# A change to a kernel

A Trainium2 kernel in raw Bass. Each change is traced through the code before it is run; then its result is given, and at the end why.

## The inputs

From the reference program:

~~~python
kernel_name = 'mk_adj_ffn_d4_adj_r2_3319c2'
~~~

The reference program's inputs, by name, type and shape:

~~~text
x: float32 [1354, 128]
adj: float32 [1354, 1354]
L0_gnn_W: float32 [128, 128]
L0_ffn_ln_w: float32 [128]
L0_ffn_ln_b: float32 [128]
L0_ffn_W: float32 [128, 128]
L0_ffn_b: float32 [128]
L1_gnn_W: float32 [128, 128]
L1_gnn_b: float32 [128]
L1_ffn_ln1_w: float32 [128]
L1_ffn_ln2_w: float32 [128]
L1_ffn_wq: float32 [128, 128]
L1_ffn_wk: float32 [64, 128]
L1_ffn_wv: float32 [64, 128]
L1_ffn_wo: float32 [128, 128]
L1_ffn_router_w: float32 [8, 128]
L1_ffn_w1: float32 [8, 341, 128]
L1_ffn_w2: float32 [8, 128, 341]
L1_ffn_w3: float32 [8, 341, 128]
L2_gnn_W: float32 [128]
L2_ffn_router_w1: float32 [128, 64]
L2_ffn_router_b1: float32 [64]
L2_ffn_router_w2: float32 [64, 6]
L2_ffn_router_b2: float32 [6]
L2_ffn_expert_w1: float32 [6, 128, 128]
L2_ffn_expert_b1: float32 [6, 128]
L2_ffn_expert_w2: float32 [6, 128, 128]
L2_ffn_expert_b2: float32 [6, 128]
L2_ffn_expert_w3: float32 [6, 128, 128]
L2_ffn_expert_b3: float32 [6, 128]
L3_gnn_W: float32 [128, 128]
L3_ffn_Wr: float32 [128, 8]
L3_ffn_br: float32 [8]
L3_ffn_W1: float32 [8, 128, 128]
L3_ffn_b1: float32 [8, 128]
L3_ffn_g1: float32 [8, 128]
L3_ffn_be1: float32 [8, 128]
L3_ffn_m1: float32 [8, 128]
L3_ffn_v1: float32 [8, 128]
L3_ffn_W2: float32 [8, 128, 128]
L3_ffn_b2: float32 [8, 128]
L3_ffn_g2: float32 [8, 128]
L3_ffn_be2: float32 [8, 128]
L3_ffn_m2: float32 [8, 128]
L3_ffn_v2: float32 [8, 128]
L3_ffn_Wo: float32 [8, 128, 128]
L3_ffn_bo: float32 [8, 128]
~~~

## The kernel

This version passes the check below. Parts that the changes do not touch are left out, as marked.

~~~python
from contextlib import ExitStack
import numpy as np
import concourse.bass as bass
from concourse import mybir
F32 = mybir.dt.float32
F32R = mybir.dt.float32r
ALU = mybir.AluOpType
ACT = mybir.ActivationFunctionType
AX = mybir.AxisListType
P = 128
T = 1354
NT = -(-T // P)
TP = NT * P
GROUPS = [range(4 * g, min(4 * g + 4, NT)) for g in range(-(-NT // 4))]
NG = len(GROUPS)
WIDTH = [P * len(g) for g in GROUPS]
COLS = [slice(512 * g, 512 * g + WIDTH[g]) for g in range(NG)]
FG = [range(3 * g, min(3 * g + 3, NT)) for g in range(-(-NT // 3))]
NF = len(FG)
FCOLS = [slice(P * g[0], P * (g[-1] + 1)) for g in FG]
EPS_LN = 1e-5
ITERS = 30
HID = 3 * P
EPS_RMS = 1e-6
EPS_BN = 1e-3
E1, E2, E3 = 8, 6, 8
MASKED = -1e30
GAIN = 100.0
HEADS, KV_HEADS, HD = 4, 2, 32
def tile(buf, t):
    return buf[:, t * P:(t + 1) * P]
def recurrent_slots(eng, slot):
    end = ITERS * NF
    def fixed(n):
        slot(lambda c: (n + c) % NF, lambda c: n + c + 1, lambda c: 0 <= n + c < end)
    for n in range(-NF, 0):
        fixed(n)
    with eng.Fori(0, ITERS - 1) as i:
        for k in range(NF):
            slot(lambda c: (k + c) % NF, lambda c: i * NF + (k + c + 1), lambda c: True)
    for n in range(end - NF, end):
        fixed(n)
class Unit:
    def __init__(self, n, at, expert, pair):
        self.n = n
        self.group = at % NG
        self.slot = at // NG % 2
        self.parity = at % 2
        self.expert = expert
        self.pair = pair
def expert_slots(eng, experts, lag, work):
    two = 2 * NG
    total = NG * experts
    def fixed(n):
        work(lambda c: Unit(n + c, n + c, (n + c) // NG, (n + c) // two) if 0 <= n + c < total else None)
    for n in range(two):
        fixed(n)
    with eng.Fori(0, experts // 2 - 2) as i:
        for k in range(two):
            work(lambda c: Unit(i * two + (two + k + c), k + c, i * 2 + (2 + (k + c) // NG), i + (1 + (k + c) // two)))
    for n in range(total - two, total + lag):
        fixed(n)
def wait_count(eng, semaphore, count):
    if not isinstance(count, int) or count > 0:
        eng.wait_ge(semaphore, count)
def build(nc, d, out, adj_lo_dram):
    ctx = ExitStack()
    with ctx:
        def sb(name, shape, dt=F32):
            return ctx.enter_context(nc.sbuf_tensor(name, shape, dt))
        def sem(name):
            return ctx.enter_context(nc.semaphore(name))
# ... lines 73 to 78 left out
        R = [sb(f"work{i}", [P, TP]) for i in range(5)]
        ident = sb("ident", [P, P])
# ... lines 81 to 108 left out
        lg = sb("lg", [P, NT, 8])
        probs = sb("probs", [P, NT, 8])
        first = sb("first", [P, NT, 8])
        second = sb("second", [P, NT, 8])
        score = sb("score", [P, NT, 8])
        wgt = sb("wgt", [P, NT, 8])
        descend = sb("descend", [P, 8])
        rt = sb("rt", [P, 6, NT])
        w_raw = R[0][:, 0:2 * HID]
        w_hi = [sb(f"w_hi{i}", [P, 2 * HID], F32R) for i in range(2)]
        w_lo = [sb(f"w_lo{i}", [P, 2 * HID], F32R) for i in range(2)]
        w2_both = sb("w2_both", [P, 2 * HID])
        w2 = [w2_both[:, HID * i:HID * (i + 1)] for i in range(2)]
        k_scratch = w2_both[0:64, :]
        wcol = [sb(f"wcol{i}", [P, NT]) for i in range(2)]
        pcol = [sb(f"pcol{i}", [P, 4]) for i in range(2)]
        par2 = sb("par2", [P, 4, 8])
        par3 = sb("par3", [P, 4, 8])
# ... lines 127 to 132 left out
        r2_b2 = sb("r2_b2", [P, 8])
# ... lines 134 to 136 left out
        r3_b = sb("r3_b", [P, 8])
        b3 = sb("b3", [8, 2, P])
# ... lines 139 to 151 left out
        PS = [ctx.enter_context(nc.psum_tensor(f"bank{b}", [P, 512], F32)) for b in range(8)]
# ... lines 153 to 180 left out
        s_xup = sem("x_updated")
# ... lines 182 to 220 left out
        s_e = sem("exp_ready")
        s_pv = sem("pv_done")
        s_y = sem("head_output_ready")
        s_yl = sem("head_sums_copied")
        s_wo = sem("attention_projected")
        s_x2 = sem("attention_residual")
        s_lgp = sem("router_product")
        s_lg = sem("logits_shifted")
        s_ex = sem("router_exp")
        s_wgt = sem("expert_weights_ready")
        s_hid = sem("router_hidden_product")
        s_hidc = sem("router_hidden_ready")
        s_m2 = sem("top2_difference")
        s_e2 = sem("top2_exp")
# ... lines 235 to 246 left out
        s_wtc = sem("weights_transposed_copied")
# ... lines 248 to 250 left out
        s_exp = [{k: sem(f"l{n}_{k}") for k in ("even_loaded", "odd_loaded", "w1_hi", "w1_lo", "product1", "hidden1", "product2", "hidden2",
                                                "product3", "column", "accumulated")} for n in (2, 3)]
# ... lines 253 to 257 left out
        QS = [adj_lo[:, h, :] for h in range(HEADS)]
        KS = [adj_lo[:, HEADS + v, :] for v in range(KV_HEADS)]
        QH, QL, KHL = (adj_lo[:, HEADS + KV_HEADS + n, :] for n in range(3))
        VA = R[0][:].rearrange("p (t v c) -> p t v c", v=KV_HEADS, c=2 * HD)
        PT = [R[1][:, 0:512], R[1][:, 512:1024], R[2][:, 0:512]]
        RL = R[2][:, 512:1024]
        YT = R[3]
        MT = R[4][:, 0:512].rearrange("p (t h c) -> p t h c", h=HEADS, c=HD)
        HB = [[R[1 + j][:, 512 * b:512 * b + 512] for j in range(3)] for b in range(2)]
        SB = [R[4][:, 512 * b:512 * b + 512] for b in range(2)]
# ... lines 268 to 270 left out
        def max_pieces(g, h):
            for t in GROUPS[g]:
                for c in range(g + 1):
                    yield t, 512 * c, (512 if c < g else (t - 4 * g + 1) * P), c
        def key_steps(g):
            for kt in range(GROUPS[g][-1] + 1):
                yield kt, max(0, kt - 4 * g) * P
        def keys_before(g, h):
            return sum(HEADS * len(list(key_steps(b))) for b in range(g)) + h * len(list(key_steps(g)))
# ... lines 280 to 322 left out
            def moe_up(e):
                sp.dma_start(w_raw.rearrange("p (a n) -> p a n", a=1), d["moe_w13"][:, bass.ds(e, 1), :]).then_inc(s_raw, 16)
            def moe_down(e, s):
                sp.dma_start(w2[s].rearrange("p (a n) -> p a n", a=1), d["moe_w2"][:, bass.ds(e, 1), :]).then_inc(s_w2[s], 16)
# ... lines 327 to 345 left out
                def load(e, s):
                    sp.dma_start(w2[s].rearrange("p (a n) -> p a n", a=1), d[src][:, bass.ds(e, 1), :]).then_inc(loaded[s], 16)
# ... lines 348 to 358 left out
        def _(pe):
# ... lines 360 to 375 left out
            def aggregate(q, self_loop):
                for g in range(NG):
                    pe.wait_ge(s_hi, NG * aggregate.calls + g + 1)
                    pe.wait_ge(s_lo, NG * aggregate.calls + g + 1)
                    if g < NG - 1:
                        for k in GROUPS[g]:
                            for c in range(NG):
                                tile_product(k, c, k == 0, False)
                            if self_loop:
                                self_product(k)
                for c in range(NG):
                    for k in GROUPS[-1]:
                        last = tile_product(k, c, False, k == NT - 1 and not (self_loop and c == NG - 1))
                    if self_loop and c == NG - 1:
                        for k in GROUPS[-1]:
                            last = self_product(k, stop=k == NT - 1)
                    last.then_inc(s_agg, 1)
                aggregate.calls += 1
            aggregate.calls = 0
            def tile_product(k, c, first, end):
                dst = PS[c][:, 0:WIDTH[c]]
                mm(dst, tile(split_hi, k), adj_hi[:, k, COLS[c]], start=first, stop=False)
                mm(dst, tile(split_hi, k), adj_lo[:, k, COLS[c]], start=False, stop=False)
                return mm(dst, tile(split_lo, k), adj_hi[:, k, COLS[c]], start=False, stop=end)
            def self_product(k, stop=False):
                dst = tile(PS[k // 4], k % 4)
                mm(dst, tile(split_hi, k), ident_r[:], start=False, stop=False)
                return mm(dst, tile(split_lo, k), ident_r[:], start=False, stop=stop)
            def mix(q, w):
                for g in range(NG):
                    pe.wait_ge(s_aggt, NG * q + g + 1)
                    for t in GROUPS[g]:
                        dst = tile(PS[3 + g], t % 4)
                        if w is None:
                            last = nc.tensor.transpose(dst, tile(R[1], t), ident[:])
                        else:
                            last = mm(dst, tile(R[1], t), gnn_w[:, w, :], start=True, stop=True)
                    last.then_inc(s_mix, 1)
# ... lines 414 to 433 left out
            def transpose_operand(n):
                for g in range(NG):
                    pe.wait_ge(s_tin, NG * n + g + 1)
                    for t in GROUPS[g]:
                        last = nc.tensor.transpose(tile(PS[g], t % 4), tile(R[0], t), ident[:])
                    last.then_inc(s_tt, 1)
            def three(dst, a_hi, a_lo, b_hi, b_lo, start=True, stop=True):
                mm(dst, a_hi, b_hi, start=start, stop=False)
                mm(dst, a_hi, b_lo, start=False, stop=False)
                return mm(dst, a_lo, b_hi, start=False, stop=stop)
# ... lines 444 to 465 left out
            def values(n, g, h, step, first_key, last_key):
                kt, o = step
                pe.wait_ge(s_e, n + 1)
                mm(PS[5 + (g * HEADS + h) % 2][0:2 * HD, o:WIDTH[g]], VA[:, kt, h // 2, :], PT[n % 3][:, 0:WIDTH[g] - o],
                   start=first_key, stop=last_key).then_inc(s_pv, 1)
# ... lines 471 to 543 left out
            expert_slots(pe, E1, 1, moe)
            pe.wait_ge(s_reload, 16 * (E1 - 1))
            pe.wait_ge(s_ma, NG * E1)
            aggregate(2, False)
            mix(2, None)
            def bias_term(n, experts):
                pe.wait_ge(s_wgt, n + 1)
                for g in range(NG):
                    for t in GROUPS[g]:
                        last = mm(PS[g][0:experts, (t % 4) * P:(t % 4 + 1) * P], wgt[:, t, 0:experts], ident[:], start=True, stop=True)
                    last.then_inc(s_wt, 1)
                for g in range(NG):
                    pe.wait_ge(s_wtc, NG * n + g + 1)
                    for t in GROUPS[g]:
                        last = mm(tile(PS[3 + g], t % 4), R[3][0:experts, t * P:(t + 1) * P], b3[0:experts, n, :], start=True, stop=True)
                    last.then_inc(s_b3, 1)
            def expert_layer(n, experts):
                sems = s_exp[n]
                def work(unit):
                    one, two, three_ = unit(0), unit(-1), unit(-2)
                    if one:
                        if one.group == 0:
                            pe.wait_ge(sems["w1_lo"], one.expert + 1)
                        three(PS[one.parity][:, 0:WIDTH[one.group]], w_hi[one.slot][:, 0:P], w_lo[one.slot][:, 0:P],
                              split_hi[:, COLS[one.group]], split_lo[:, COLS[one.group]]).then_inc(sems["product1"], 1)
                    if two:
                        pe.wait_ge(sems["hidden1"], two.n + 1)
                        mm(PS[2 + two.parity][:, 0:WIDTH[two.group]], w2[two.slot][:, P:2 * P], HB[two.parity][0][:, 0:WIDTH[two.group]],
                           start=True, stop=True).then_inc(sems["product2"], 1)
                    if three_:
                        pe.wait_ge(sems["hidden2"], three_.n + 1)
                        wait_count(pe, sems["accumulated"], three_.n - 1)
                        for t in GROUPS[three_.group]:
                            last = mm(tile(PS[4 + three_.parity], t % 4), tile(HB[three_.parity][1], t % 4), w2[three_.slot][:, 2 * P:3 * P],
                                      start=True, stop=True)
                        last.then_inc(sems["product3"], 1)
                expert_slots(pe, experts, 2, work)
            transpose_operand(2)
            pe.wait_ge(s_tlo, 3 * NG)
            pe.wait_ge(s_xup, 1)
            pe.wait_ge(s_wlo, 3)
            for g in range(NG):
                three(PS[3 + g][:, 0:WIDTH[g]], r2_hi[:], r2_lo[:], split_hi[:, COLS[g]], split_lo[:, COLS[g]]).then_inc(s_hid, 1)
            for t in range(NT):
                if t % 4 == 0:
                    pe.wait_ge(s_hidc, t // 4 + 1)
                last = mm(PS[6][:, t * 8:t * 8 + E2], R[1][0:64, t * P:(t + 1) * P], r2_w2[0:64, 0:E2], start=True, stop=True)
            last.then_inc(s_lgp, 1)
            bias_term(0, E2)
            pe.wait_ge(s_xup, 2)
            expert_layer(0, E2)
            pe.wait_ge(s_exp[0]["accumulated"], NG * E2)
            aggregate(3, False)
            mix(3, 2)
            transpose_operand(3)
            pe.wait_ge(s_tlo, 4 * NG)
            for t in range(NT):
                last = three(PS[6][:, t * 8:t * 8 + 8], tile(split_hi, t), tile(split_lo, t), r3_hi[:], r3_lo[:])
            last.then_inc(s_lgp, 1)
            bias_term(1, E3)
            pe.wait_ge(s_xup, 4)
            expert_layer(1, E3)
        @block.scalar
        def _(act):
            order = [0]
            def link(ins):
                order[0] += 1
                ins.then_inc(s_act, 1)
                act.wait_ge(s_act, order[0])
            for k in range(NT):
                act.wait_ge(s_adj[k % 4], 16 * (k // 4 + 1))
                nc.scalar.activation(adj_hi[:, k, :], R[k % 4][:], ACT.Copy).then_inc(s_adj_hi, 1)
            act.wait_ge(s_deg_row, 1)
            for g in range(NG):
                ins = nc.scalar.activation(R[4][0:1, COLS[g]], PS[g][0:1, 0:WIDTH[g]], ACT.Copy)
            ins.then_inc(s_deg_sb, 1)
            def hi_part(n):
                for g in range(NG):
                    act.wait_ge(s_feat, NG * n + g + 1)
                    nc.scalar.activation(split_hi[:, COLS[g]], R[0][:, COLS[g]], ACT.Copy).then_inc(s_hi, 1)
            def copy_aggregate(q):
                for g in range(NG):
                    act.wait_ge(s_agg, NG * q + g + 1)
                    if q == 2:
                        ins = nc.scalar.activation(R[1][:, COLS[g]], PS[g][:, 0:WIDTH[g]], ACT.Identity, scale=l2_scale[:, 0:1])
                    else:
                        ins = nc.scalar.activation(R[1][:, COLS[g]], PS[g][:, 0:WIDTH[g]], ACT.Copy)
                    ins.then_inc(s_aggt, 1)
# ... lines 632 to 658 left out
            def squares(n):
                for g in range(NG):
                    if n == 0:
                        act.wait_ge(s_xn, g + 1)
                    else:
                        act.wait_ge(s_x2, g + 1)
                    for t in GROUPS[g]:
                        ins = nc.scalar.activation(tile(R[1], t), tile(xn, t), ACT.Square, accum_out=ssq[:, t:t + 1])
                    ins.then_inc(s_sq3, 1)
            def operand_hi(n):
                for g in range(NG):
                    act.wait_ge(s_tt, NG * n + g + 1)
                    nc.scalar.activation(split_hi[:, COLS[g]], PS[g][:, 0:WIDTH[g]], ACT.Copy).then_inc(s_thi, 1)
# ... lines 672 to 689 left out
            def copy_head(g, h):
                act.wait_ge(s_pv, keys_before(g, h) + len(list(key_steps(g))))
                if h == 0 and g > 0:
                    act.wait_ge(s_y, g)
                bank = PS[5 + (g * HEADS + h) % 2]
                nc.scalar.activation(YT[HD * h:HD * (h + 1), COLS[g]], bank[0:HD, 0:WIDTH[g]], ACT.Copy)
                nc.scalar.activation(RL[HD * h:HD * (h + 1), 0:WIDTH[g]], bank[HD:2 * HD, 0:WIDTH[g]], ACT.Copy).then_inc(s_yl, 1)
# ... lines 697 to 719 left out
            operand_hi(1)
            def router_exp(n):
                act.wait_ge(s_lg, n + 1)
                nc.scalar.activation(probs[:], lg[:], ACT.Exp).then_inc(s_ex, 1)
            router_exp(0)
            nc.scalar.preload_act_table(ACT.Silu)
            def split_moe(s, count):
                act.wait_ge(s_raw, count)
                nc.scalar.activation(w_hi[s][:], w_raw, ACT.Copy, scale=a_ln2[:, 0:1]).then_inc(s_mhi, 1)
            def moe(unit):
                up = unit(0)
                if not up:
                    return
                w = WIDTH[up.group]
                for j in range(3):
                    b = (up.parity + j) % 2
                    act.wait_ge(s_mp, up.n * 3 + (j + 1))
                    nc.scalar.activation(SB[b][:, 0:w], PS[b][:, 0:w], ACT.Silu).then_inc(s_ms, 1)
                if up.group == 1 and unit(NG):
                    split_moe(1 - up.slot, up.expert * 16 + 32)
            split_moe(0, 16)
            expert_slots(act, E1, 0, moe)
            hi_part(2)
            copy_aggregate(2)
            def expert_layer(n, experts):
                sems = s_exp[n]
                def hidden(layer, u):
                    act.wait_ge(sems[f"product{layer}"], u.n + 1)
                    w = WIDTH[u.group]
                    nc.scalar.activation(HB[u.parity][layer - 1][:, 0:w], PS[2 * (layer - 1) + u.parity][:, 0:w], ACT.Relu,
                                         scale=pcol[u.slot][:, 2 * layer - 2:2 * layer - 1],
                                         bias=pcol[u.slot][:, 2 * layer - 1:2 * layer]).then_inc(sems[f"hidden{layer}"], 1)
                def work(unit):
                    one, two, ahead = unit(0), unit(-1), unit(NG)
                    if one:
                        hidden(1, one)
                    if two:
                        hidden(2, two)
                    if one and one.group == 1 and ahead:
                        split_expert(n, ahead.slot, ahead.pair * 16 + 16)
                split_expert(n, 0, 16)
                expert_slots(act, experts, 1, work)
            def split_expert(n, s, count):
                sems = s_exp[n]
                act.wait_ge(sems["odd_loaded" if s else "even_loaded"], count)
                nc.scalar.activation(w_hi[s][:, 0:P], w2[s][:, 0:P], ACT.Copy).then_inc(sems["w1_hi"], 1)
            def transposed_weights(n, experts):
                for g in range(NG):
                    act.wait_ge(s_wt, NG * n + g + 1)
                    nc.scalar.activation(R[3][0:experts, COLS[g]], PS[g][0:experts, 0:WIDTH[g]], ACT.Copy).then_inc(s_wtc, 1)
            operand_hi(2)
            for g in range(NG):
                act.wait_ge(s_hid, g + 1)
                nc.scalar.activation(R[1][:, COLS[g]], PS[3 + g][:, 0:WIDTH[g]], ACT.Relu, bias=r2_b1[:, 0:1]).then_inc(s_hidc, 1)
            router_exp(1)
            act.wait_ge(s_m2, 1)
            nc.scalar.activation(rt[:, 5, :], rt[:, 4, :], ACT.Exp).then_inc(s_e2, 1)
            transposed_weights(0, E2)
            expert_layer(0, E2)
            hi_part(3)
            copy_aggregate(3)
            operand_hi(3)
            router_exp(2)
            transposed_weights(1, E3)
            expert_layer(1, E3)
        @block.gpsimd
        def _(pool):
            order = [0]
            def link(ins):
                order[0] += 1
                ins.then_inc(s_pool, 1)
                pool.wait_ge(s_pool, order[0])
# ... lines 792 to 822 left out
            def slot(place, count, valid):
                if valid(1):
                    g = place(1)
                    c = slice(FG[g][0], FG[g][-1] + 1)
                    pool.wait_ge(s_hv, count(1))
                    nc.gpsimd.tensor_tensor(rs[:, c], mv[:, c, 1], eps_h[:, c], ALU.add).then_inc(s_ve, 1)
                    pool.wait_ge(s_ve, count(1))
                    nc.gpsimd.tensor_tensor(rss[:, c], rs[:, c], power[:, c], ALU.pow).then_inc(s_hr, 1)
                if valid(4):
                    c = FCOLS[place(4)]
                    pool.wait_ge(s_t, count(4))
                    nc.gpsimd.tensor_tensor(R[0][:, c], R[0][:, c], R[1][:, c], ALU.add).then_inc(s_h1, 1)
            recurrent_slots(pool, slot)
            rstd(2)
            def rms(n):
                for g in range(NG):
                    c = slice(GROUPS[g][0], GROUPS[g][-1] + 1)
                    pool.wait_ge(s_sq3, NG * n + g + 1)
                    link(nc.gpsimd.tensor_scalar(ssq[:, c], ssq[:, c], 1 / P, EPS_RMS, ALU.mult, ALU.add))
                    nc.gpsimd.tensor_tensor(rnorm[:, c], ssq[:, c], power[:, c], ALU.pow).then_inc(s_rms, 1)
# ... lines 843 to 854 left out
        def _(dve):
            order = [0]
            def link(ins):
                order[0] += 1
                ins.then_inc(s_dve, 1)
                dve.wait_ge(s_dve, order[0])
            def adj_tile(k):
                dve.wait_ge(s_adj_hi, k + 1)
                nc.vector.tensor_tensor(adj_lo[:, k, :], R[k % 4][:], adj_hi[:, k, :].bitcast(F32), ALU.subtract).then_inc(s_adj_lo, 1)
            def norm_stats(src):
                for g in range(NG):
                    for t in GROUPS[g]:
                        ins = nc.vector.bn_stats(stats[:, t, :], tile(src, t))
                    link(ins)
                    for t in GROUPS[g]:
                        ins = nc.vector.bn_aggr(mv[:, t, :], stats[:, t, :])
                    ins.then_inc(s_var, 1)
            def normalise(dst, n, ready, groups=GROUPS):
                for group in groups:
                    dve.wait_ge(s_rstd, NG * n + group[-1] // 4 + 1)
                    for t in group:
                        ins = nc.vector.tensor_scalar(tile(dst, t), tile(x, t), mv[:, t, 0:1], rss[:, t:t + 1], ALU.subtract, ALU.mult)
                    ins.then_inc(ready, 1)
            def lo_part(n):
                for g in range(NG):
                    dve.wait_ge(s_hi, NG * n + g + 1)
                    nc.vector.tensor_tensor(split_lo[:, COLS[g]], R[0][:, COLS[g]], split_hi[:, COLS[g]].bitcast(F32), ALU.subtract).then_inc(s_lo, 1)
            def operand_lo(n):
                for g in range(NG):
                    dve.wait_ge(s_thi, NG * n + g + 1)
                    nc.vector.tensor_tensor(split_lo[:, COLS[g]], PS[g][:, 0:WIDTH[g]], split_hi[:, COLS[g]].bitcast(F32), ALU.subtract).then_inc(s_tlo, 1)
            def times_rms(n):
                for g in range(NG):
                    dve.wait_ge(s_rms, NG * n + g + 1)
                    for t in GROUPS[g]:
                        ins = nc.vector.tensor_scalar(tile(R[0], t), tile(xn, t), rnorm[:, t:t + 1], None, ALU.mult)
                    ins.then_inc(s_tin, 1)
            def over(small, experts):
                return small.unsqueeze(2).to_broadcast([P, NT, experts])
            def softmax(n, experts, bias):
                dve.wait_ge(s_lgp, n + 1)
                src = PS[6][:, 0:NT * 8].rearrange("p (t e) -> p t e", e=8)[:, :, 0:experts]
                l, p = lg[:, :, 0:experts], probs[:, :, 0:experts]
                if bias is None:
                    link(nc.vector.tensor_copy(l, src))
                else:
                    link(nc.vector.tensor_tensor(l, src, bias[:, 0:experts].unsqueeze(1).to_broadcast([P, NT, experts]), ALU.add))
                link(nc.vector.tensor_reduce(rt[:, 0, :], l, AX.X, ALU.max))
                nc.vector.tensor_tensor(l, l, over(rt[:, 0, :], experts), ALU.subtract).then_inc(s_lg, 1)
                dve.wait_ge(s_ex, n + 1)
                link(nc.vector.tensor_reduce(rt[:, 0, :], p, AX.X, ALU.add))
                link(nc.vector.reciprocal(rt[:, 1, :], rt[:, 0, :]))
                link(nc.vector.tensor_tensor(p, p, over(rt[:, 1, :], experts), ALU.mult))
            def best(onehot, src, experts, value):
                sc = score[:, :, 0:experts]
                link(nc.vector.tensor_reduce(rt[:, value, :], src, AX.X, ALU.max))
                link(nc.vector.tensor_tensor(sc, src, over(rt[:, value, :], experts), ALU.is_equal))
                link(nc.vector.tensor_tensor(sc, sc, descend[:, 0:experts].unsqueeze(1).to_broadcast([P, NT, experts]), ALU.mult))
                link(nc.vector.tensor_reduce(rt[:, 0, :], sc, AX.X, ALU.max))
                link(nc.vector.tensor_tensor(onehot, sc, over(rt[:, 0, :], experts), ALU.is_equal))
            def top2(experts):
                f, s2, l, p = (b[:, :, 0:experts] for b in (first, second, lg, probs))
                best(f, p, experts, 2)
                link(nc.vector.scalar_tensor_tensor(l, f, -2.0, p, ALU.mult, ALU.add))
                best(s2, l, experts, 3)
            def accumulate(dst_bank, s, g):
                for t in GROUPS[g]:
                    ins = nc.vector.scalar_tensor_tensor(tile(x, t), tile(dst_bank, t % 4), wcol[s][:, t:t + 1], tile(x, t), ALU.mult, ALU.add)
                return ins
            def later_layers():
# ... lines 925 to 960 left out
                def divide(g):
                    dve.wait_ge(s_yl, HEADS * (g + 1))
                    link(nc.vector.reciprocal(RL[:, 0:WIDTH[g]], RL[:, 0:WIDTH[g]]))
                    nc.vector.tensor_tensor(YT[:, COLS[g]], YT[:, COLS[g]], RL[:, 0:WIDTH[g]], ALU.mult).then_inc(s_y, 1)
                for kind, g, h, item in schedule:
# ... lines 966 to 970 left out
                    elif kind == "rows":
# ... lines 972 to 980 left out
                        nc.vector.scalar_tensor_tensor(MT[:, 0:nt, :, 1], m_neg[:, 0:n].rearrange("p (t h) -> p t h", h=HEADS), -1.0, hi3,
                                                       ALU.mult, ALU.subtract).then_inc(s_m, 1)
                    elif kind == "key":
                        continue
# ... lines 985 to 990 left out
                for g in range(NG):
                    dve.wait_ge(s_wo, g + 1)
                    nc.vector.tensor_tensor(xn[:, COLS[g]], xn[:, COLS[g]], PS[g][:, 0:WIDTH[g]], ALU.add).then_inc(s_x2, 1)
                dve.wait_ge(s_x2, NG)
                link(nc.vector.tensor_tensor(x[:], x[:], xn[:], ALU.add))
                times_rms(1)
                operand_lo(1)
                softmax(0, E1, None)
                top2(E1)
                link(nc.vector.tensor_tensor(rt[:, 4, :], rt[:, 2, :], rt[:, 3, :], ALU.add))
                link(nc.vector.tensor_scalar(rt[:, 4, :], rt[:, 4, :], 1e-9, None, ALU.add))
                link(nc.vector.reciprocal(rt[:, 5, :], rt[:, 4, :]))
                link(nc.vector.tensor_tensor(wgt[:], first[:], over(rt[:, 2, :], E1), ALU.mult))
                link(nc.vector.tensor_tensor(second[:], second[:], over(rt[:, 3, :], E1), ALU.mult))
                link(nc.vector.tensor_tensor(wgt[:], wgt[:], second[:], ALU.add))
                link(nc.vector.tensor_tensor(wgt[:], wgt[:], over(rt[:, 5, :], E1), ALU.mult))
                def split_moe(s, count):
                    dve.wait_ge(s_mhi, count)
                    nc.vector.scalar_tensor_tensor(w_lo[s][:], w_raw, a_ln2[:, 0:1], w_hi[s][:].bitcast(F32), ALU.mult, ALU.subtract).then_inc(s_mlo, 1)
                def moe(unit):
                    up, down, ahead = unit(0), unit(-1), unit(NG)
                    if up:
# ... lines 1013 to 1020 left out
                    if down:
                        wait_count(dve, s_ma, down.n - 2)
                        if down.group == 0:
                            nc.vector.tensor_copy(wcol[down.slot][:].unsqueeze(2), wgt[:, :, bass.ds(down.expert, 1)]).then_inc(s_wcol, 1)
                            dve.wait_ge(s_wcol, down.expert + 1)
                        dve.wait_ge(s_my, down.n + 1)
                        accumulate(PS[4 + down.parity], down.slot, down.group).then_inc(s_ma, 1)
                split_moe(0, 1)
                expert_slots(dve, E1, 1, moe)
                dve.wait_ge(s_ma, NG * E1)
                norm_stats(x)
                normalise(R[0], 4, s_feat)
                lo_part(2)
                for g in range(NG):
                    dve.wait_ge(s_mix, 2 * NG + g + 1)
                    ins = nc.vector.tensor_tensor(x[:, COLS[g]], x[:, COLS[g]], PS[3 + g][:, 0:WIDTH[g]], ALU.add)
                ins.then_inc(s_xup, 1)
                dve.wait_ge(s_xup, 1)
                def add_bias_term(n):
                    for g in range(NG):
                        dve.wait_ge(s_b3, NG * n + g + 1)
                        ins = nc.vector.tensor_tensor(x[:, COLS[g]], x[:, COLS[g]], PS[3 + g][:, 0:WIDTH[g]], ALU.add)
                    return ins
                def expert_layer(n, experts, par):
                    sems = s_exp[n]
                    def split_expert(e, s):
                        nc.vector.tensor_copy(pcol[s][:].unsqueeze(2), par[:, :, bass.ds(e, 1)])
                        dve.wait_ge(sems["w1_hi"], e + 1)
                        nc.vector.tensor_tensor(w_lo[s][:, 0:P], w2[s][:, 0:P], w_hi[s][:, 0:P].bitcast(F32), ALU.subtract).then_inc(sems["w1_lo"], 1)
                    def work(unit):
                        one, three_, ahead = unit(0), unit(-2), unit(NG)
                        if one and one.group == 1 and ahead:
                            wait_count(dve, sems["hidden2"], one.n - 1)
                            split_expert(ahead.expert, ahead.slot)
                        if three_:
                            wait_count(dve, sems["accumulated"], three_.n - 2)
                            if three_.group == 0:
                                nc.vector.tensor_copy(wcol[three_.slot][:].unsqueeze(2), wgt[:, :, bass.ds(three_.expert, 1)]).then_inc(sems["column"], 1)
                                dve.wait_ge(sems["column"], three_.expert + 1)
                            dve.wait_ge(sems["product3"], three_.n + 1)
                            accumulate(PS[4 + three_.parity], three_.slot, three_.group).then_inc(sems["accumulated"], 1)
                    split_expert(0, 0)
                    expert_slots(dve, experts, 2, work)
                    dve.wait_ge(sems["accumulated"], NG * experts)
                norm_stats(x)
                normalise(R[0], 5, s_tin)
                operand_lo(2)
                softmax(1, E2, r2_b2)
                top2(E2)
                nc.vector.tensor_tensor(rt[:, 4, :], rt[:, 3, :], rt[:, 2, :], ALU.subtract).then_inc(s_m2, 1)
                dve.wait_ge(s_e2, 1)
                link(nc.vector.tensor_scalar(rt[:, 0, :], rt[:, 5, :], 1.0, None, ALU.add))
                link(nc.vector.reciprocal(rt[:, 1, :], rt[:, 0, :]))
                link(nc.vector.tensor_tensor(rt[:, 5, :], rt[:, 5, :], rt[:, 1, :], ALU.mult))
                w = wgt[:, :, 0:E2]
                link(nc.vector.tensor_tensor(w, first[:, :, 0:E2], over(rt[:, 1, :], E2), ALU.mult))
                link(nc.vector.tensor_tensor(second[:, :, 0:E2], second[:, :, 0:E2], over(rt[:, 5, :], E2), ALU.mult))
                nc.vector.tensor_tensor(w, w, second[:, :, 0:E2], ALU.add).then_inc(s_wgt, 1)
                dve.wait_ge(s_wgt, 1)
                add_bias_term(0).then_inc(s_xup, 1)
                dve.wait_ge(s_xup, 2)
                expert_layer(0, E2, par2)
                norm_stats(x)
                normalise(R[0], 6, s_feat)
                lo_part(3)
                for g in range(NG):
                    dve.wait_ge(s_mix, 3 * NG + g + 1)
                    for t in GROUPS[g]:
                        ins = nc.vector.scalar_tensor_tensor(tile(x, t), tile(PS[3 + g], t % 4), sinv[:, t:t + 1], tile(x, t), ALU.mult, ALU.add)
                ins.then_inc(s_xup, 1)
                dve.wait_ge(s_xup, 3)
                dve.wait_ge(s_bnr, 2)
                for k in range(2):
                    link(nc.vector.tensor_tensor(par3[:, 2 * k, :], bn[:, 5 * k, :], bn[:, 5 * k + 3, :], ALU.mult))
# ... lines 1095 to 1097 left out
                norm_stats(x)
                normalise(R[0], 7, s_tin)
                operand_lo(3)
                softmax(2, E3, r3_b)
                nc.vector.tensor_copy(wgt[:], probs[:]).then_inc(s_wgt, 1)
                dve.wait_ge(s_wgt, 2)
                add_bias_term(1).then_inc(s_xup, 1)
                dve.wait_ge(s_xup, 4)
                expert_layer(1, E3, par3)
            dve.wait_ge(s_consts, 1)
            nc.vector.tensor_copy(ones_r[:], ones[:]).then_inc(s_consts, 1)
            dve.wait_ge(s_small, 5 * 16)
# ... lines 1110 to 1182 left out
        def _(sp):
            sp.wait_ge(s_final, 1)
            full = NT - 1
            sp.dma_start(out[0:full * P, :].rearrange("(t p) c -> p t c", p=P),
                         x[:, 0:full * P].rearrange("p (t c) -> p t c", c=P)).then_inc(s_out, 16)
            sp.dma_start(out[full * P:T, :], x[0:T - full * P, full * P:]).then_inc(s_out, 16)
            sp.wait_ge(s_out, 32)
def kernel(**inputs):
# ... lines 1191 to 1194 left out
    def rep(v):
        return np.broadcast_to(v, (P,) + v.shape)
# ... lines 1197 to 1216 left out
    arrays["cos"] = np.tile(np.cos(emb).T, (P // HD, 1)).astype(f32)
    arrays["sin"] = np.tile(np.sin(emb).T * sign, (P // HD, 1)).astype(f32)
    def rotated(w):
        return w.reshape(-1, 2, HD // 2, P)[:, ::-1].reshape(w.shape)
# ... lines 1221 to 1240 left out
    def layers3(w1, w2, w3):
        return np.concatenate([w.transpose(1, 0, 2) for w in (w1, w2, w3)], axis=2)
    def columns(v, n=8):
        full = np.zeros((P, n), f32)
        full[:, :v.shape[0]] = v.T
        return full
# ... lines 1247 to 1271 left out
    for name, v in arrays.items():
        sent[f"in_{name}"] = np.ascontiguousarray(v)
        d[name] = nc.dram_tensor(f"in_{name}", v.shape, F32, kind="ExternalInput").ap()
    out = nc.dram_tensor("out_x", (T, P), F32, kind="ExternalOutput").ap()
    adj_lo_dram = nc.dram_tensor("adj_lo_store", (P, NT, TP), F32).ap()
# ... lines 1277 to 1280 left out
~~~

## The check

Each version is built for the chip and then run in the instruction-level simulator with its race detector on. The run must end, and the outputs must be finite and agree with the reference within bounds. A version can fail by a data race, a semaphore race, a deadlock, NaN or inf, wrong values, a read of memory that it has not written, or a refusal by the build. The simulator fills memory that was never written with NaN and refuses most reads of bytes that still belong to an earlier tile.

## Change 1, to the kernel above

~~~diff
--- before.py
+++ after.py
@@ -48,13 +48,15 @@
         self.parity = at % 2
         self.expert = expert
         self.pair = pair
-def expert_slots(eng, experts, lag, work):
+def expert_slots(eng, experts, lag, work, after=None):
     two = 2 * NG
     total = NG * experts
     def fixed(n):
         work(lambda c: Unit(n + c, n + c, (n + c) // NG, (n + c) // two) if 0 <= n + c < total else None)
     for n in range(two):
         fixed(n)
+        if after and n in after:
+            after[n]()
     with eng.Fori(0, experts // 2 - 2) as i:
         for k in range(two):
             work(lambda c: Unit(i * two + (two + k + c), k + c, i * 2 + (2 + (k + c) // NG), i + (1 + (k + c) // two)))
@@ -221,6 +223,7 @@
         s_e = sem("exp_ready")
         s_pv = sem("pv_done")
         s_y = sem("head_output_ready")
+        s_badd = sem("bias_terms_added")
         s_yl = sem("head_sums_copied")
         s_wo = sem("attention_projected")
         s_x2 = sem("attention_residual")
@@ -546,17 +549,27 @@
             pe.wait_ge(s_ma, NG * E1)
             aggregate(2, False)
             mix(2, None)
-            def bias_term(n, experts):
-                pe.wait_ge(s_wgt, n + 1)
-                for g in range(NG):
+            def bias_slots(n, experts):
+                def transposed(g):
+                    pe.wait_ge(s_wgt, n + 1)
+                    if g > 0:
+                        pe.wait_ge(s_wtc, NG * n + g)
                     for t in GROUPS[g]:
-                        last = mm(PS[g][0:experts, (t % 4) * P:(t % 4 + 1) * P], wgt[:, t, 0:experts], ident[:], start=True, stop=True)
+                        last = mm(PS[7][0:experts, (t % 4) * P:(t % 4 + 1) * P], wgt[:, t, 0:experts], ident[:], start=True, stop=True)
                     last.then_inc(s_wt, 1)
-                for g in range(NG):
+                def product(g):
                     pe.wait_ge(s_wtc, NG * n + g + 1)
+                    if g > 0:
+                        pe.wait_ge(s_badd, NG * n + g)
                     for t in GROUPS[g]:
-                        last = mm(tile(PS[3 + g], t % 4), R[3][0:experts, t * P:(t + 1) * P], b3[0:experts, n, :], start=True, stop=True)
+                        last = mm(tile(PS[6], t % 4), R[3][0:experts, t * P:(t + 1) * P], b3[0:experts, n, :], start=True, stop=True)
                     last.then_inc(s_b3, 1)
+                def after_slot(m):
+                    if m >= 3:
+                        product(m - 3)
+                    if m <= 4:
+                        transposed(m - 2)
+                return {m: (lambda m=m: after_slot(m)) for m in range(2, 6)}
             def expert_layer(n, experts):
                 sems = s_exp[n]
                 def work(unit):
@@ -577,7 +590,7 @@
                             last = mm(tile(PS[4 + three_.parity], t % 4), tile(HB[three_.parity][1], t % 4), w2[three_.slot][:, 2 * P:3 * P],
                                       start=True, stop=True)
                         last.then_inc(sems["product3"], 1)
-                expert_slots(pe, experts, 2, work)
+                expert_slots(pe, experts, 2, work, bias_slots(n, experts))
             transpose_operand(2)
             pe.wait_ge(s_tlo, 3 * NG)
             pe.wait_ge(s_xup, 1)
@@ -589,8 +602,6 @@
                     pe.wait_ge(s_hidc, t // 4 + 1)
                 last = mm(PS[6][:, t * 8:t * 8 + E2], R[1][0:64, t * P:(t + 1) * P], r2_w2[0:64, 0:E2], start=True, stop=True)
             last.then_inc(s_lgp, 1)
-            bias_term(0, E2)
-            pe.wait_ge(s_xup, 2)
             expert_layer(0, E2)
             pe.wait_ge(s_exp[0]["accumulated"], NG * E2)
             aggregate(3, False)
@@ -600,8 +611,6 @@
             for t in range(NT):
                 last = three(PS[6][:, t * 8:t * 8 + 8], tile(split_hi, t), tile(split_lo, t), r3_hi[:], r3_lo[:])
             last.then_inc(s_lgp, 1)
-            bias_term(1, E3)
-            pe.wait_ge(s_xup, 4)
             expert_layer(1, E3)
         @block.scalar
         def _(act):
@@ -721,8 +730,6 @@
             def router_exp(n):
                 act.wait_ge(s_lg, n + 1)
                 nc.scalar.activation(probs[:], lg[:], ACT.Exp).then_inc(s_ex, 1)
-            router_exp(0)
-            nc.scalar.preload_act_table(ACT.Silu)
             def split_moe(s, count):
                 act.wait_ge(s_raw, count)
                 nc.scalar.activation(w_hi[s][:], w_raw, ACT.Copy, scale=a_ln2[:, 0:1]).then_inc(s_mhi, 1)
@@ -738,10 +745,12 @@
                 if up.group == 1 and unit(NG):
                     split_moe(1 - up.slot, up.expert * 16 + 32)
             split_moe(0, 16)
+            router_exp(0)
+            nc.scalar.preload_act_table(ACT.Silu)
             expert_slots(act, E1, 0, moe)
             hi_part(2)
             copy_aggregate(2)
-            def expert_layer(n, experts):
+            def expert_layer(n, experts, after):
                 sems = s_exp[n]
                 def hidden(layer, u):
                     act.wait_ge(sems[f"product{layer}"], u.n + 1)
@@ -757,31 +766,32 @@
                         hidden(2, two)
                     if one and one.group == 1 and ahead:
                         split_expert(n, ahead.slot, ahead.pair * 16 + 16)
-                split_expert(n, 0, 16)
-                expert_slots(act, experts, 1, work)
+                expert_slots(act, experts, 1, work, after)
             def split_expert(n, s, count):
                 sems = s_exp[n]
                 act.wait_ge(sems["odd_loaded" if s else "even_loaded"], count)
                 nc.scalar.activation(w_hi[s][:, 0:P], w2[s][:, 0:P], ACT.Copy).then_inc(sems["w1_hi"], 1)
             def transposed_weights(n, experts):
-                for g in range(NG):
+                def copy(g):
                     act.wait_ge(s_wt, NG * n + g + 1)
-                    nc.scalar.activation(R[3][0:experts, COLS[g]], PS[g][0:experts, 0:WIDTH[g]], ACT.Copy).then_inc(s_wtc, 1)
+                    nc.scalar.activation(R[3][0:experts, COLS[g]], PS[7][0:experts, 0:WIDTH[g]], ACT.Copy).then_inc(s_wtc, 1)
+                return {2 + g: (lambda g=g: copy(g)) for g in range(NG)}
             operand_hi(2)
+            split_expert(0, 0, 16)
             for g in range(NG):
                 act.wait_ge(s_hid, g + 1)
                 nc.scalar.activation(R[1][:, COLS[g]], PS[3 + g][:, 0:WIDTH[g]], ACT.Relu, bias=r2_b1[:, 0:1]).then_inc(s_hidc, 1)
             router_exp(1)
-            act.wait_ge(s_m2, 1)
-            nc.scalar.activation(rt[:, 5, :], rt[:, 4, :], ACT.Exp).then_inc(s_e2, 1)
-            transposed_weights(0, E2)
-            expert_layer(0, E2)
+            def second_exp():
+                act.wait_ge(s_m2, 1)
+                nc.scalar.activation(rt[:, 5, :], rt[:, 4, :], ACT.Exp).then_inc(s_e2, 1)
+            expert_layer(0, E2, {0: second_exp, **transposed_weights(0, E2)})
             hi_part(3)
             copy_aggregate(3)
             operand_hi(3)
+            split_expert(1, 0, 16)
             router_exp(2)
-            transposed_weights(1, E3)
-            expert_layer(1, E3)
+            expert_layer(1, E3, transposed_weights(1, E3))
         @block.gpsimd
         def _(pool):
             order = [0]
@@ -891,16 +901,18 @@
                     ins.then_inc(s_tin, 1)
             def over(small, experts):
                 return small.unsqueeze(2).to_broadcast([P, NT, experts])
-            def softmax(n, experts, bias):
+            def softmax_begin(n, experts, bias):
                 dve.wait_ge(s_lgp, n + 1)
                 src = PS[6][:, 0:NT * 8].rearrange("p (t e) -> p t e", e=8)[:, :, 0:experts]
-                l, p = lg[:, :, 0:experts], probs[:, :, 0:experts]
+                l = lg[:, :, 0:experts]
                 if bias is None:
                     link(nc.vector.tensor_copy(l, src))
                 else:
                     link(nc.vector.tensor_tensor(l, src, bias[:, 0:experts].unsqueeze(1).to_broadcast([P, NT, experts]), ALU.add))
                 link(nc.vector.tensor_reduce(rt[:, 0, :], l, AX.X, ALU.max))
                 nc.vector.tensor_tensor(l, l, over(rt[:, 0, :], experts), ALU.subtract).then_inc(s_lg, 1)
+            def softmax_end(n, experts):
+                p = probs[:, :, 0:experts]
                 dve.wait_ge(s_ex, n + 1)
                 link(nc.vector.tensor_reduce(rt[:, 0, :], p, AX.X, ALU.add))
                 link(nc.vector.reciprocal(rt[:, 1, :], rt[:, 0, :]))
@@ -995,15 +1007,6 @@
                 link(nc.vector.tensor_tensor(x[:], x[:], xn[:], ALU.add))
                 times_rms(1)
                 operand_lo(1)
-                softmax(0, E1, None)
-                top2(E1)
-                link(nc.vector.tensor_tensor(rt[:, 4, :], rt[:, 2, :], rt[:, 3, :], ALU.add))
-                link(nc.vector.tensor_scalar(rt[:, 4, :], rt[:, 4, :], 1e-9, None, ALU.add))
-                link(nc.vector.reciprocal(rt[:, 5, :], rt[:, 4, :]))
-                link(nc.vector.tensor_tensor(wgt[:], first[:], over(rt[:, 2, :], E1), ALU.mult))
-                link(nc.vector.tensor_tensor(second[:], second[:], over(rt[:, 3, :], E1), ALU.mult))
-                link(nc.vector.tensor_tensor(wgt[:], wgt[:], second[:], ALU.add))
-                link(nc.vector.tensor_tensor(wgt[:], wgt[:], over(rt[:, 5, :], E1), ALU.mult))
                 def split_moe(s, count):
                     dve.wait_ge(s_mhi, count)
                     nc.vector.scalar_tensor_tensor(w_lo[s][:], w_raw, a_ln2[:, 0:1], w_hi[s][:].bitcast(F32), ALU.mult, ALU.subtract).then_inc(s_mlo, 1)
@@ -1025,8 +1028,19 @@
                             dve.wait_ge(s_wcol, down.expert + 1)
                         dve.wait_ge(s_my, down.n + 1)
                         accumulate(PS[4 + down.parity], down.slot, down.group).then_inc(s_ma, 1)
+                def route():
+                    softmax_end(0, E1)
+                    top2(E1)
+                    link(nc.vector.tensor_tensor(rt[:, 4, :], rt[:, 2, :], rt[:, 3, :], ALU.add))
+                    link(nc.vector.tensor_scalar(rt[:, 4, :], rt[:, 4, :], 1e-9, None, ALU.add))
+                    link(nc.vector.reciprocal(rt[:, 5, :], rt[:, 4, :]))
+                    link(nc.vector.tensor_tensor(wgt[:], first[:], over(rt[:, 2, :], E1), ALU.mult))
+                    link(nc.vector.tensor_tensor(second[:], second[:], over(rt[:, 3, :], E1), ALU.mult))
+                    link(nc.vector.tensor_tensor(wgt[:], wgt[:], second[:], ALU.add))
+                    link(nc.vector.tensor_tensor(wgt[:], wgt[:], over(rt[:, 5, :], E1), ALU.mult))
                 split_moe(0, 1)
-                expert_slots(dve, E1, 1, moe)
+                softmax_begin(0, E1, None)
+                expert_slots(dve, E1, 1, moe, {0: route})
                 dve.wait_ge(s_ma, NG * E1)
                 norm_stats(x)
                 normalise(R[0], 4, s_feat)
@@ -1037,21 +1051,24 @@
                 ins.then_inc(s_xup, 1)
                 dve.wait_ge(s_xup, 1)
                 def add_bias_term(n):
-                    for g in range(NG):
+                    def add(g):
+                        dve.wait_ge(s_exp[n]["accumulated"], g + 2)
                         dve.wait_ge(s_b3, NG * n + g + 1)
-                        ins = nc.vector.tensor_tensor(x[:, COLS[g]], x[:, COLS[g]], PS[3 + g][:, 0:WIDTH[g]], ALU.add)
-                    return ins
-                def expert_layer(n, experts, par):
+                        nc.vector.tensor_tensor(x[:, COLS[g]], x[:, COLS[g]], PS[6][:, 0:WIDTH[g]], ALU.add).then_inc(s_badd, 1)
+                        dve.wait_ge(s_badd, NG * n + g + 1)
+                    return {3 + g: (lambda g=g: add(g)) for g in range(NG)}
+                def split_expert(n, par, e, s):
                     sems = s_exp[n]
-                    def split_expert(e, s):
-                        nc.vector.tensor_copy(pcol[s][:].unsqueeze(2), par[:, :, bass.ds(e, 1)])
-                        dve.wait_ge(sems["w1_hi"], e + 1)
-                        nc.vector.tensor_tensor(w_lo[s][:, 0:P], w2[s][:, 0:P], w_hi[s][:, 0:P].bitcast(F32), ALU.subtract).then_inc(sems["w1_lo"], 1)
+                    nc.vector.tensor_copy(pcol[s][:].unsqueeze(2), par[:, :, bass.ds(e, 1)])
+                    dve.wait_ge(sems["w1_hi"], e + 1)
+                    nc.vector.tensor_tensor(w_lo[s][:, 0:P], w2[s][:, 0:P], w_hi[s][:, 0:P].bitcast(F32), ALU.subtract).then_inc(sems["w1_lo"], 1)
+                def expert_layer(n, experts, par, after):
+                    sems = s_exp[n]
                     def work(unit):
                         one, three_, ahead = unit(0), unit(-2), unit(NG)
                         if one and one.group == 1 and ahead:
                             wait_count(dve, sems["hidden2"], one.n - 1)
-                            split_expert(ahead.expert, ahead.slot)
+                            split_expert(n, par, ahead.expert, ahead.slot)
                         if three_:
                             wait_count(dve, sems["accumulated"], three_.n - 2)
                             if three_.group == 0:
@@ -1059,27 +1076,28 @@
                                 dve.wait_ge(sems["column"], three_.expert + 1)
                             dve.wait_ge(sems["product3"], three_.n + 1)
                             accumulate(PS[4 + three_.parity], three_.slot, three_.group).then_inc(sems["accumulated"], 1)
-                    split_expert(0, 0)
-                    expert_slots(dve, experts, 2, work)
+                    expert_slots(dve, experts, 2, work, after)
                     dve.wait_ge(sems["accumulated"], NG * experts)
                 norm_stats(x)
                 normalise(R[0], 5, s_tin)
                 operand_lo(2)
-                softmax(1, E2, r2_b2)
-                top2(E2)
-                nc.vector.tensor_tensor(rt[:, 4, :], rt[:, 3, :], rt[:, 2, :], ALU.subtract).then_inc(s_m2, 1)
-                dve.wait_ge(s_e2, 1)
-                link(nc.vector.tensor_scalar(rt[:, 0, :], rt[:, 5, :], 1.0, None, ALU.add))
-                link(nc.vector.reciprocal(rt[:, 1, :], rt[:, 0, :]))
-                link(nc.vector.tensor_tensor(rt[:, 5, :], rt[:, 5, :], rt[:, 1, :], ALU.mult))
-                w = wgt[:, :, 0:E2]
-                link(nc.vector.tensor_tensor(w, first[:, :, 0:E2], over(rt[:, 1, :], E2), ALU.mult))
-                link(nc.vector.tensor_tensor(second[:, :, 0:E2], second[:, :, 0:E2], over(rt[:, 5, :], E2), ALU.mult))
-                nc.vector.tensor_tensor(w, w, second[:, :, 0:E2], ALU.add).then_inc(s_wgt, 1)
-                dve.wait_ge(s_wgt, 1)
-                add_bias_term(0).then_inc(s_xup, 1)
-                dve.wait_ge(s_xup, 2)
-                expert_layer(0, E2, par2)
+                split_expert(0, par2, 0, 0)
+                softmax_begin(1, E2, r2_b2)
+                def best_two():
+                    softmax_end(1, E2)
+                    top2(E2)
+                    nc.vector.tensor_tensor(rt[:, 4, :], rt[:, 3, :], rt[:, 2, :], ALU.subtract).then_inc(s_m2, 1)
+                def weigh_two():
+                    dve.wait_ge(s_e2, 1)
+                    link(nc.vector.tensor_scalar(rt[:, 0, :], rt[:, 5, :], 1.0, None, ALU.add))
+                    link(nc.vector.reciprocal(rt[:, 1, :], rt[:, 0, :]))
+                    link(nc.vector.tensor_tensor(rt[:, 5, :], rt[:, 5, :], rt[:, 1, :], ALU.mult))
+                    w = wgt[:, :, 0:E2]
+                    link(nc.vector.tensor_tensor(w, first[:, :, 0:E2], over(rt[:, 1, :], E2), ALU.mult))
+                    link(nc.vector.tensor_tensor(second[:, :, 0:E2], second[:, :, 0:E2], over(rt[:, 5, :], E2), ALU.mult))
+                    nc.vector.tensor_tensor(w, w, second[:, :, 0:E2], ALU.add).then_inc(s_wgt, 1)
+                    dve.wait_ge(s_wgt, 1)
+                expert_layer(0, E2, par2, {0: best_two, 1: weigh_two, **add_bias_term(0)})
                 norm_stats(x)
                 normalise(R[0], 6, s_feat)
                 lo_part(3)
@@ -1088,7 +1106,7 @@
                     for t in GROUPS[g]:
                         ins = nc.vector.scalar_tensor_tensor(tile(x, t), tile(PS[3 + g], t % 4), sinv[:, t:t + 1], tile(x, t), ALU.mult, ALU.add)
                 ins.then_inc(s_xup, 1)
-                dve.wait_ge(s_xup, 3)
+                dve.wait_ge(s_xup, 2)
                 dve.wait_ge(s_bnr, 2)
                 for k in range(2):
                     link(nc.vector.tensor_tensor(par3[:, 2 * k, :], bn[:, 5 * k, :], bn[:, 5 * k + 3, :], ALU.mult))
@@ -1098,12 +1116,13 @@
                 norm_stats(x)
                 normalise(R[0], 7, s_tin)
                 operand_lo(3)
-                softmax(2, E3, r3_b)
-                nc.vector.tensor_copy(wgt[:], probs[:]).then_inc(s_wgt, 1)
-                dve.wait_ge(s_wgt, 2)
-                add_bias_term(1).then_inc(s_xup, 1)
-                dve.wait_ge(s_xup, 4)
-                expert_layer(1, E3, par3)
+                split_expert(1, par3, 0, 0)
+                softmax_begin(2, E3, r3_b)
+                def weigh_all():
+                    softmax_end(2, E3)
+                    nc.vector.tensor_copy(wgt[:], probs[:]).then_inc(s_wgt, 1)
+                    dve.wait_ge(s_wgt, 2)
+                expert_layer(1, E3, par3, {0: weigh_all, **add_bias_term(1)})
             dve.wait_ge(s_consts, 1)
             nc.vector.tensor_copy(ones_r[:], ones[:]).then_inc(s_consts, 1)
             dve.wait_ge(s_small, 5 * 16)
~~~

### Trace

1. The hunks in order.
- `expert_slots` gains `after`, callbacks after static slots 0..5.
- New semaphore `s_badd`.
- PE: `bias_term` (banks 0-2, then 3-5) becomes `bias_slots` (bank 7 for transposes, bank 6 for products), run after slots 2..5. The waits `s_xup` 2 and 4 go.
- ACT: `router_exp(0)` moves behind `split_moe(0, 16)`. `split_expert(n, 0, 16)` moves behind `operand_hi`. `second_exp` and the three weight copies move behind slots, reading `PS[7]`, writing `R[3]`.
- DVE: softmax is cut in two. `route`, `best_two`, `weigh_two`, `weigh_all` and the bias adds become callbacks. `split_expert` is hoisted and takes `n, par`. The wait `s_xup` 3 becomes 2.

2. Sizes: NT = 11, NG = 3, widths 512, 512, 384; `two` = 6. Totals are 24, 18, 24 units. Static slots are 0..5, and every callback key (ACT 0, 2-4; PE 2-5; DVE 0, 1, 3-5) lies in them, so none is dropped. `after` defaults to None for the callers that omit it. `split_expert(n, par, ahead.expert, ahead.slot)` matches its new signature.

3. Who increments `s_xup`? The add after mix 2 gives 1, the add after mix 3 gives 2. The bias adds no longer count. Printed waits are PE 1, DVE 1 and DVE 2, all reachable. The SP code is partly left out, so a hidden wait on `s_xup` cannot be judged.

4. MoE start. ACT: `split_moe(0,16)`, then `router_exp(0)` waiting `s_lg` 1. DVE: `split_moe(0,1)` waiting `s_mhi` 1, then `softmax_begin` giving `s_lg`. ACT gives `s_mhi` before it needs `s_lg`, so there is no cycle among printed lines. The load behind `s_raw` has left-out waits. DVE slot 0 needs `s_ms` from ACT slots, which follow `router_exp(0)`; that needs only `s_lg`, given before DVE slot 0. `route` then waits `s_ex` 1, already on its way.

5. Is `wgt` ready for the MoE? The first reader is the `wcol` copy at DVE slot 1 (`unit(-1)` = unit 0, lag 1). `route` runs after slot 0 and its last write is under `link`, which waits. Closed. `s_mlo` 1 now precedes the DVE read of `PS[6]`; could PE's MoE write bank 6? Printed readers use `PS[b]` with b in 0, 1 and `PS[4 + down.parity]`; the PE `moe` body is left out.

6. Layer 0 before its slots. PE `transpose_operand(2)`, `s_tlo` 9, hidden products in banks 3-5. ACT `operand_hi(2)`, then `split_expert(0,0,16)` writes `w_hi[0]`: its last MoE readers finished before `s_ma` 24, upstream of `s_tin`. DVE `split_expert(0, par2, 0, 0)` waits `w1_hi` 1, which ACT gives after the load and before the Relus. Then DVE waits `s_lgp` 2, which needs ACT's Relus, and ACT is past its split. No cycle. ACT `router_exp(1)` waits `s_lg` 2, from `softmax_begin`.

7. What did PE's `s_xup` 2 guard? Unit 0 writes bank 0: its transpose readers are closed by `s_tlo` 9. Product2 writes banks 2, 3; product3 banks 4, 5: the ACT Relu reads of 3-5 are closed by `s_hidc` 3. ACT's `hidden` writes `HB[..][0]`, part of `R[1]`, read by PE's `r2_w2` product: that precedes `s_lgp` 2, hence `s_lg` 2, which ACT waited. Closed.

8. Slots 0 and 1. PE 0: `w1_lo` 1, product1 = 1. ACT 0: hidden1 = 1, then `second_exp` waits `s_m2`. DVE 0: no work, then `best_two` waits `s_ex` 2 and gives `s_m2`. DVE 1: unit 1, ahead unit 4 (expert 1, slot 1), waits `w1_hi` 2. ACT 1 needs product1 = 2 and product2 = 1, both PE slot 1, then gives it. `weigh_two` waits `s_e2` 1 (already given) and gives `s_wgt` 1. `rt[:, 5, :]` is written by ACT after `s_m2` and read after `s_e2`. `softmax_end` rewrites `rt[:, 0, :]` only after `s_ex`, which follows the `s_lg` increment of the reader.

9. Slot 2. PE: unit 2 rewrites bank 0; `hidden1` 1 was waited at slot 1. Unit 0 product3 in bank 4. Then `transposed(0)`: `s_wgt` 1, bank 7, `s_wt` 1. ACT: hidden1 = 3, hidden2 = 2, then `copy(0)`, `s_wtc` 1. DVE: `wcol[0]` copied after `s_wgt`, accumulate unit 0, `accumulated` 1.

10. Slot 3. PE needs `w1_lo` 2 (DVE slot 1), `hidden1` 3, `hidden2` 2, all before `copy(0)`. Then `product(0)`: `s_wtc` 1, bank 6, `s_b3` 1; `transposed(1)` waits `s_wtc` 1. ACT `copy(1)`: `s_wt` 2. DVE accumulates unit 1, then `add(0)`: `accumulated` 2, `s_b3` 1, `s_badd` 1.

11. Slot 4. PE needs `hidden1` 4, `hidden2` 3 (ACT slot 3) and `accumulated` 1. Then `product(1)`: `s_wtc` 2, `s_badd` 1, both from slot 3 callbacks; `transposed(2)` waits `s_wtc` 2. DVE: `hidden2` 3, `w1_hi` 3 from ACT slot 4, whose reload `even_loaded` 32 depends on left-out SP waits unaltered here; the work inside PE slot 4 does not need that reload. `add(1)` waits `accumulated` 3, `s_b3` 2.

12. Slot 5. PE: `accumulated` 2, `hidden2` 4, then `product(2)` with `s_wtc` 3 and `s_badd` 2, all from slot 4. DVE `add(2)`: `accumulated` 4 = units 0..3, done at its slot 5; `s_b3` 3. No cycle anywhere in slots 0..5.

13. Could accumulates on `x` race with the adds? `add(g)` waits `accumulated` g+2, covering unit g. The next accumulate on group g is unit g+3 at slot g+5, after `dve.wait_ge(s_badd, NG * n + g + 1)`. Closed. A middle Fori trip has no callbacks.

14. Do two engines meet in bank 6 or 7? Bank 7: PE rewrites only after `s_wtc` g, the completed ACT read. Bank 6: the softmax read ends before `s_lg`, hence before `s_wgt` 1; later rewrites wait `s_badd`. The Trainium skill's PSUM page calls for guarding by bank and quadrant, and that is what these semaphores do. Each group is `start=True, stop=True` on its own columns, so cleared bits harm nothing.

15. Layer 1. The removed `s_xup` 4 guarded the bias products in banks 3-5, now in bank 6; as for banks 3-5 of mix 3, DVE reads them before `s_xup` 2, waits it, then gives `s_tin` 12, which PE waits. `R[3]`'s old readers ended by `s_b3` 3; bank 6's new logits follow `add(2)`. `par3` is written before `split_expert(1, par3, 0, 0)`. `weigh_all` gives `s_wgt` 2, and `transposed` waits n + 1 = 2. Counts `s_wt`, `s_wtc`, `s_b3`, `s_badd` start at 3 and waits use NG * n. The last slot ends with `accumulated` 24.

16. New operands: ACT and DVE read PSUM in fp32, PE reads SBUF; Pool gets nothing new. All are legal. Each counter that the change touches has one engine incrementing it.

17. Weighing: no printed line fails. The riskiest new access is the reuse of bank 6, softmax source and then bias product, closed by `s_wgt` and `pe.wait_ge(s_badd, NG * n + g)`. The remaining risk is a left-out SP or PE `moe` line. A pass is expected.

Verdict before the run: it passes the check (chance of passing: 87 in 100).

### Result

The version passed the check.

## Why change 1 passed

A near version deadlocked:

~~~text
DeadlockException: Deadlock detected!
simulate(): machine quiescent with 58 timeline(s) still parked — deadlock:
  core 0 I-2742: parked on SemWait { wait: SyncWait { sync_type: semaphore, id: 144, ant_name: Some("to_transpose_ready"), wait_mode: sem_ge_imm, wait_value: Some(10), wait_reg: None }, receive_overhead_ns: 29 }
  core 0 I-2762: parked
~~~

From that version to this one:

~~~diff
--- before.py
+++ after.py
@@ -1107,5 +1107,5 @@
                         ins = nc.vector.scalar_tensor_tensor(tile(x, t), tile(PS[3 + g], t % 4), sinv[:, t:t + 1], tile(x, t), ALU.mult, ALU.add)
                 ins.then_inc(s_xup, 1)
-                dve.wait_ge(s_xup, 3)
+                dve.wait_ge(s_xup, 2)
                 dve.wait_ge(s_bnr, 2)
                 for k in range(2):
~~~

The easiest place to break was the meaning of `s_xup`. Before the change it was incremented four times: after mix 2, after the first bias term, after mix 3 and after the second bias term. The change moves both bias increments to `s_badd`, so mix 2 gives 1 and mix 3 gives 2, and nothing printed gives 3.

The line that keeps this right is `dve.wait_ge(s_xup, 2)` after the mix 3 adds. The near version kept `dve.wait_ge(s_xup, 3)` there. The Vector engine then stops before `normalise(R[0], 7, s_tin)`, so `s_tin` stays at 3 * NG = 9. In `transpose_operand(3)` the Tensor engine waits for NG * 3 + 0 + 1 = 10. The message shows exactly such a wait, "to_transpose_ready" with value 10. That this name belongs to `s_tin` is likely, since its declaration is left out. This wait is the downstream victim, and the cause is the unreachable 3. The rule comes from the code: a wait value must not exceed the increments that can precede it.

The same wait also orders the adds to `x` before `norm_stats(x)`. Inside the slots, `dve.wait_ge(s_badd, NG * n + g + 1)` orders each bias add before the next accumulate on that group, and `pe.wait_ge(s_badd, NG * n + g)` protects bank 6.

On a chip. No chip run of this version is shown, and a pass in the simulator leaves that open.

The trace in hindsight. The forecast was right. Step 3 decided it: it recounted `s_xup` as 1 and 2 and found the waits reachable, which is the count the near version missed. Steps 8 to 13 traced the callbacks without a cycle.

Step 12 is false in "all from slot 4": `accumulated` 2 comes from unit 1, at the Vector engine's slot 3. The wait is still met.

Steps 3, 4, 5 and 11 leaned on left-out SP lines or the Tensor and Vector `moe` bodies. Step 4's "DVE slot 0 needs `s_ms`" rests on such lines. The pass settles, for the simulator, that no hidden wait on `s_xup` blocks and that the unseen MoE and reload lines cause no reported fault.

To carry over. When a change moves some increments of a shared counting semaphore to another semaphore, recount every remaining increment and lower every later wait on the old one, including waits an engine makes on its own increments.
